# A change to a kernel

A Trainium2 kernel in raw Bass. Each change is traced through the code before it is run; then its result is given, and at the end why.

## The inputs

From the reference program:

~~~python
kernel_name = 'mk_metaformer_d2_conv_nhwc768_r4_fcccb0'
~~~

The reference program's inputs, by name, type and shape:

~~~text
x: float32 [8, 16, 16, 192]
L0_conv_qkv_w: float32 [576, 192]
L0_conv_qkv_b: float32 [576]
L0_conv_proj_w: float32 [192, 192]
L0_conv_proj_b: float32 [192]
L0_conv_rel_pos_h: float32 [27, 16]
L0_conv_rel_pos_w: float32 [27, 16]
L0_ffn_Wg: float32 [192, 8]
L0_ffn_bg: float32 [8]
L0_ffn_W1: float32 [8, 192, 768]
L0_ffn_b1: float32 [8, 768]
L0_ffn_W2: float32 [8, 768, 192]
L0_ffn_b2: float32 [8, 192]
L1_conv_qkv_w: float32 [144, 48]
L1_conv_proj_w: float32 [192, 192]
L1_conv_proj_b: float32 [192]
L1_ffn_gate_w: float32 [8, 192]
L1_ffn_w1: float32 [8, 192, 768]
L1_ffn_b1: float32 [8, 768]
L1_ffn_w2: float32 [8, 768, 192]
L1_ffn_b2: float32 [8, 192]
~~~

## The kernel

This version passes the check below. Parts that the changes do not touch are left out, as marked.

~~~python
from contextlib import ExitStack
import concourse.bass as bass
from concourse import mybir
F32 = mybir.dt.float32
F32R = mybir.dt.float32r
BF16 = mybir.dt.bfloat16
F16 = mybir.dt.float16
I32 = mybir.dt.int32
ALU = mybir.AluOpType
ACT = mybir.ActivationFunctionType
AX = mybir.AxisListType
P = 128
IMGS, SIDE, C = 8, 16, 192
# ... lines 14 to 18 left out
BT = T // BLKS
TPB = BT // P
NEG = -float(2 ** 30)
WS, NH, HD = 14, 12, 16
WA = WS * WS
WAH = WA // 2
# ... lines 25 to 27 left out
NB = 2 * NB1
PADS = 240
HG = 6
HC = 3
CPB = NH // HC
# ... lines 33 to 44 left out
SPU = 8
E, F, FT = 8, 768, 768 // P
SLOTS = 42
MT = (2 * T - E) // P + E
KA, KB = P, C - P
W1C, W2C = 2 * F, FT * C
LN_EPS = (1e-6, 1e-5, 1e-6, 1e-5)
def build(nc, a, out):
    ctx = ExitStack()
    with ctx:
# ... lines 55 to 58 left out
        def dram(name, shape):
            return nc.dram_tensor(name, shape, F32, kind="Internal").ap()
# ... lines 61 to 70 left out
        cst = sb("cst", [P, a["cst"].shape[1]])
# ... lines 72 to 81 left out
        rstd = sb("rstd", [P, BLKS, TPB])
        veps = sb("veps", [P, BLKS, TPB])
# ... lines 84 to 90 left out
        nm = sb("nm", [HC, 2, BT], F32R)
# ... lines 92 to 102 left out
        ps = ctx.enter_context(nc.psum_tensor("ps", [P, 8, 512], F32))
        at = 0
        CST, CST_AT = {}, {}
        for name, n in (("ident", 128), ("rev", E), ("lt", E * E), ("tok", TILES), ("iots", SLOTS), ("ones", 1), ("power", 1),
                        ("tri", P // 2), ("iot", P // 2), ("mask", 2 * TILES * E + E), ("slots", SLOTS // 2)):
            CST[name], CST_AT[name] = cst[:, at:at + n], at
            at += n
        ident = CST["ident"]
        trib, iotb, onesb, iotsb = (CST[n].bitcast(BF16) for n in ("tri", "iot", "ones", "slots"))
        maskb = CST["mask"].bitcast(BF16).rearrange("p (h n) -> p h n", h=2)
# ... lines 113 to 142 left out
        ck, cq, cpt = ar(9216, [BT]), ar(9728, [BT]), ar(10240, [PADS])
# ... lines 144 to 167 left out
        q0 = qq[:, :].rearrange("p (c h n) -> p c h n", c=CPB, h=HC)
        k0 = kk[:, :].rearrange("p (c h n) -> p c h n", c=CPB, h=HC)
        S = {}
        def s_(name):
            if name not in S:
                S[name] = sem(name)
            return S[name]
# ... lines 175 to 179 left out
        first, rest = range(1), range(1, BLKS)
        TURNS = [(0, first), (0, rest), (1, range(BLKS - 1)), (1, range(BLKS - 1, BLKS))]
        TURNS += [(2, range(b, b + 1)) for b in range(BLKS)]
        TURNS += [(3, range(b, b + 1)) for b in range(BLKS)]
        def turn_of(n, bs):
            return TURNS.index((n, bs)) + 1
        def ln_moments(v, n, bs):
            turn = turn_of(n, bs)
            for b in bs:
# ... lines 189 to 193 left out
            v.wait_ge(s_("ln_stats"), turn)
            for b in bs:
# ... lines 196 to 198 left out
            v.wait_ge(s_("ln_mv"), turn)
            nc.vector.tensor_scalar(veps[:, bs[0]:bs[-1] + 1], mv[:, bs[0]:bs[-1] + 1, :, 1], LN_EPS[n], None, ALU.add)\
                .then_inc(s_("ln_eps"), 1)
        def ln_power(pool, n, bs):
            pool.wait_ge(s_("ln_eps"), turn_of(n, bs))
# ... lines 204 to 219 stand in the diff
            v.wait_ge(s_("ln_step"), turn * 2)
            nc.vector.scalar_tensor_tensor(r, w, 1.5, r, ALU.add, ALU.mult).then_inc(s_("ln_rstd"), 1)
            v.wait_ge(s_("ln_rstd"), turn)
        def normalise_tile(to, b, j):
            return nc.vector.tensor_scalar(to, x_sb[:, b * TPB + j, :], mv[:, b, j, 0:1], rstd[:, b, j:j + 1],
                                           ALU.subtract, ALU.mult)
        def moe_normalise(v, l, bs):
            ln_refine(v, 1 + 2 * l, bs)
            for b in bs:
# ... lines 229 to 231 left out
        def block_scales(v, n, b):
            ln_refine(v, n, range(b, b + 1))
            nc.vector.scalar_tensor_tensor(offset[:, b], mv[:, b, :, 0], -1.0, rstd[:, b], ALU.mult, ALU.mult)\
                .then_inc(s_("ln_offset"), 1)
        def block_normalise(act, n, b):
# ... lines 237 to 239 left out
            for j in range(TPB):
                last = nc.scalar.activation(normed(n, b)[:, j, :], x_sb[:, b * TPB + j, :], ACT.Identity,
                                            bias=offset[:, b, j:j + 1], scale=rstd[:, b, j:j + 1])
            last.then_inc(s_("xn_ready" if n == 2 else "nx_ready"), 1)
        def ln_transpose(pe, b):
            pe.wait_ge(s_("xn_ready"), BLKS + b + 1)
# ... lines 246 to 295 left out
        def window_pieces(s):
            rest = s[:, 2 * WA:BT].rearrange("p (i n) -> p i n", i=2)
            return (s[:, 0:2 * WA].rearrange("p (i y x) -> p i y x", i=2, x=WS),
                    rest[:, :, 0:NBD].rearrange("p i (y x) -> p i y x", x=SIDE - WS),
                    rest[:, :, NBD:NB1].rearrange("p i (y x) -> p i y x", x=WS))
# ... lines 301 to 303 left out
        ST, SM, PV, MISC = 0, 2, 5, 6
        LOGITS = 4
        STEPS = CPB * HC
        AHEAD = 2 * HC
        HEADS = BLKS * NH
        GROUPS = HEADS // HP
        UNITS = 3
        FRONT = ("x0", "x1", "t0", "t2", "r0", "r1", "t1", "r2", "v0", "v1")
        EARLY = ("x0", "x1", "t0", "t2", "r0", "r1")
        def misc_uses():
# ... lines 314 to 324 stand in the diff
                    yield "v0", b + 1, at(6, 0), at(6, 0)
                    yield "v1", b + 1, at(9, 0), at(9, 0)
                if b + 2 < BLKS:
                    yield "x0", b + 2, at(3, 0), at(3, 0)
                    yield "x1", b + 2, at(4, 0), at(4, 0)
                    yield "t0", b + 2, at(5, 0), at(5, 0)
                    yield "t2", b + 2, at(7, 0), at(7, 0)
                    yield "r0", b + 2, at(7, 1), at(8, 1)
                    yield "r1", b + 2, at(9, 2), at(11, 0)
                for cc in range(CPB):
                    if b * CPB + cc + 1 < BLKS * CPB:
                        yield "m", b * CPB + cc + 1, at(3 * cc, 1), at(3 * cc, 1)
                yield "w0", b, at(6, 2), at(6, 2)
                yield "w1", b, at(10, 2), at(10, 2)
                yield "o0", b, at(13, 1), at(13, 1)
                yield "w2", b, at(14, 2), at(14, 2)
                yield "o1", b, at(15, 2), at(15, 2)
                yield "p0", b, at(16, 2), at(16, 2)
                yield "p1", b, at(17, 1), at(17, 1)
        FULL, EMPTIED, BEFORE, BANK = {}, {}, {}, {}
        emptied = {"act_emptied": 0, "dve_emptied": 0}
        for kind, b, start, end in sorted(misc_uses(), key=lambda use: use[3]):
            by = "act_emptied" if kind[0] in "xtro" else "dve_emptied"
            emptied[by] += 1
            FULL[kind, b], EMPTIED[kind, b] = len(FULL) + 1, (by, emptied[by])
        busy = [(-1, None)] * 8
        for kind, b, start, end in sorted(misc_uses(), key=lambda use: use[2]):
# ... lines 352 to 355 left out
            BANK[kind, b], BEFORE[kind, b] = bank, busy[bank][1]
            busy[bank] = (end, EMPTIED[kind, b])
        def ln0_normalise(v, b, half):
            if b >= 2 and half == 0:
                v.wait_ge(s_("misc_full"), FULL["x1", b - 2])
            for j in (2 * half, 2 * half + 1):
                last = normalise_tile(xn[:, b % 2, j, :], b, j)
            if half:
                last.then_inc(s_("xn_ready"), 1)
        def stores(kind):
            lo, hi = slice(0, H0), slice(H0, NH)
            q_hi, q_lo = slice(0, HD), slice(QLO, QLO + HD)
            k_hi, k_lo = slice(0, HD), slice(HD, 2 * HD)
            rh, rw = slice(QREL, QREL + WS), slice(QREL + WS, QREL + 2 * WS)
            lh, lw = slice(QRELLO, QRELLO + WS), slice(QRELLO + WS, QRELLO + 2 * WS)
            f = H0 * HD // 2
            return {"t0": ((qd, q_hi, lo, src_hi, 0, 0, P), (qd, q_lo, lo, src_lo, 0, 0, P)),
                    "t2": ((kd, k_hi, lo, src_hi, 2, 0, P), (kd, k_lo, lo, src_lo, 2, 0, P)),
                    "t1": ((qd, q_hi, hi, src_hi, 1, 0, f), (qd, q_lo, hi, src_lo, 1, 0, f),
                           (kd, k_hi, hi, src_hi, 1, f, P), (kd, k_lo, hi, src_lo, 1, f, P)),
                    "r0": ((qd, rh, lo, rel_hi, 0, 0, H0 * WS), (qd, lh, lo, rel_lo, 0, 0, H0 * WS)),
                    "r1": ((qd, rw, lo, rel_hi, 1, 0, H0 * WS), (qd, lw, lo, rel_lo, 1, 0, H0 * WS)),
                    "r2": ((qd, rh, hi, rel_hi, 2, 0, f - HD // 2), (qd, lh, hi, rel_lo, 2, 0, f - HD // 2),
                           (qd, rw, hi, rel_hi, 2, f, P - HD // 2), (qd, lw, hi, rel_lo, 2, f, P - HD // 2))}[kind]
        STORED = {"t0": "kept_a", "t2": "kept_a", "r0": "kept_a", "r1": "kept_a", "t1": "kept_b", "r2": "kept_b"}
# ... lines 381 to 386 stand in the diff
                sp.dma_start(w1b[:, e], a[f"w1b_{l}"][e]).then_inc(s_("w_in"), 16)
        def attn0_sync(sp):
            def load(b, cc):
                G = b * CPB + cc
                if b:
                    sp.wait_ge(s_("st_done"), (G - CPB + 1) * HC * UNITS)
                else:
                    sp.wait_ge(s_("k_rows"), cc + 1)
                sp.wait_ge(s_(f"kept_a{b}"), 8 * 16)
                if cc >= 2:
                    sp.wait_ge(s_(f"kept_b{b}"), 8 * 16)
                hs = slice(cc * HC, (cc + 1) * HC)
                for r, lo, hi in ((0, 0, 32), (R_DUP, 0, HD), (R_REL2, 32, QLO), (R_LO, QLO, QDROWS)):
                    sp.dma_start(q0[r:r + hi - lo, cc].bitcast(F32), qd[b, lo:hi, hs]).then_inc(s_(f"chunk_in{cc}"), 16)
                for r, lo in ((R_HI, 0), (R_DUP, HD), (R_LO, 0)):
                    sp.dma_start(k0[r:r + HD, cc].bitcast(F32), kd[b, lo:lo + HD, hs]).then_inc(s_(f"chunk_in{cc}"), 16)
            def minus_max(G):
                cc = G % CPB
# ... lines 405 to 410 stand in the diff
            minus_max(0)
            for b in range(BLKS):
                ahead = b + 1 < BLKS
                minus_max(b * CPB + 1)
# ... lines 415 to 419 left out
                minus_max(b * CPB + 3)
                if ahead:
                    load(b + 1, 2)
                    minus_max(b * CPB + 4)
# ... lines 424 to 433 stand in the diff
                if m < 2:
                    rows = P if m == 0 else P // 2
                    for o, s in zip(natural_pieces(qf[0:rows, m]), window_pieces(src_w[0:rows, m])):
                        last = nc.gpsimd.tensor_copy(o, s)
# ... lines 438 to 445 stand in the diff
                pool.wait_ge(s_(EMPTIED[kind, b][0]), EMPTIED[kind, b][1])
                nc.gpsimd.tensor_copy(rel_hi[0:rows, m], rel_w[0:rows, m]).then_inc(s_("rel_rounded"), 1)
# ... lines 448 to 458 stand in the diff
                    .then_inc(s_("q_rows"), 1)
            nc.gpsimd.memset(ot[KC:KC + 1, 0], 1.0).then_inc(s_("ot_ones"), 1)
            pool.wait_ge(s_("q_rows"), CPB + 1)
            pool.wait_ge(s_("ot_ones"), 1)
            for u in range(2):
                nc.gpsimd.memset(v0[u][:, :, :, HD:VW], 1.0).then_inc(s_("v_ones"), 1)
            nc.gpsimd.memset(vpad[:, :, HD:VW], 1.0).then_inc(s_("v_ones"), 1)
# ... lines 466 to 471 stand in the diff
                rel_split("r2", b)
                if b == 0:
                    pool.wait_ge(s_("small_in"), 16 * 13)
                    nc.gpsimd.tensor_copy(vpad[:, :, 0:HD], bv0[:].rearrange("p (h c) -> p h c", c=HD))\
                        .then_inc(s_("v_ones"), 1)
        def attn0_vector(v):
            def maxima(H, u):
                cc, j = H // HC % 2, H % HC
                v.wait_ge(s_("sm_done"), H * UNITS + u + 1)
                if u < 2:
                    m = nc.vector.tensor_reduce(mxa[0:WAH, cc, 2 * u:2 * u + 2, j],
                                                ps[0:WAH, SM + u, 0:2 * WA].rearrange("p (q n) -> p q n", q=2),
                                                AX.X, ALU.max)
                else:
                    m = nc.vector.tensor_reduce(mxb[0:NB, cc, j:j + 1], ps[0:NB, SM + u, 0:NB + PADS], AX.X, ALU.max)
                m.then_inc(s_("max_done"), 1)
            def minus(G):
                v.wait_ge(s_("misc_full"), FULL["m", G])
                nc.vector.tensor_scalar(nm[0:HC, G % 2, :], ps[0:HC, BANK["m", G], :], -1.0, None, ALU.mult)\
                    .then_inc(s_("dve_emptied"), 1)
            def values(b, g):
                v.wait_ge(s_("misc_full"), FULL[f"v{g}", b])
                bank, hs = BANK[f"v{g}", b], slice(g * HG, (g + 1) * HG)
# ... lines 495 to 501 left out
            def normalise(b, g):
# ... lines 503 to 507 left out
                o = ps[:, BANK[f"w{g}", b], :].rearrange("p (t h n) -> p t h n", t=TPB, h=HP)
                nc.vector.reciprocal(rc, o[:, :, :, HD]).then_inc(s_("rc_ready"), 1)
# ... lines 510 to 513 left out
            def residual(b, half):
                v.wait_ge(s_("misc_full"), FULL[f"p{half}", b])
                xs = x_sb[:, b * TPB + 2 * half:b * TPB + 2 * half + 2, :]
                nc.vector.tensor_tensor(xs, xs, ps[:, BANK[f"p{half}", b], 0:2 * C].rearrange("p (t c) -> p t c", t=2), ALU.add)\
                    .then_inc(s_("dve_emptied"), 1)
            for g in range(2):
                values(0, g)
# ... lines 521 to 528 stand in the diff
                        values(b + 1, 0)
                    if s == 9:
                        values(b + 1, 1)
            def slot_b(b, s):
                G = (b * STEPS + s) // HC
                if s % HC == 0 and G + 1 < BLKS * CPB:
                    minus(G + 1)
                if b and s == 5:
                    residual(b - 1, 1)
                if b + 2 < BLKS and s in (1, 2):
                    ln0_normalise(v, b + 2, s - 1)
                if b == BLKS - 1 and s == 7:
                    v.wait_ge(s_("misc_full"), max(FULL["x1", b], FULL["r2", b]))
# ... lines 542 to 551 left out
            for b in range(BLKS):
                for s in range(STEPS):
                    H = b * NH + s
                    for u in range(UNITS):
                        if H + AHEAD < HEADS:
                            maxima(H + AHEAD, u)
                        if u == 0 and H:
                            slot_c(b if s else b - 1, s - 1 if s else STEPS - 1)
# ... lines 560 to 567 left out
            v.wait_ge(s_(EMPTIED["p1", BLKS - 1][0]), EMPTIED["p1", BLKS - 1][1])
        def attn0_tensor(pe):
            mm = nc.tensor.matmul
            def bank_free(pe, kind, b):
                if BEFORE[kind, b]:
                    pe.wait_ge(s_(BEFORE[kind, b][0]), BEFORE[kind, b][1])
            def transposes(b, k):
                if k == 0:
                    pe.wait_ge(s_("xn_ready"), b + 1)
                bank_free(pe, f"x{k}", b)
                for j in range(TPB):
                    last = nc.tensor.transpose(ps[0:KC, BANK[f"x{k}", b], j * P:(j + 1) * P],
                                               xn[:, b % 2, j, k * KC:(k + 1) * KC], ident)
                last.then_inc(s_("misc_full"), 1)
            def queries_and_keys(b, m):
                pe.wait_ge(s_(EMPTIED["x1", b][0]), EMPTIED["x1", b][1])
                bank_free(pe, f"t{m}", b)
                for k in range(2):
                    last = mm(ps[:, BANK[f"t{m}", b], :], wqk0[:, k, m, :], xnTb[b % 2][:, k, :],
                              start=k == 0, stop=k == 1)
                last.then_inc(s_("misc_full"), 1)
            PIECES = (range(0, 3), range(3, 7), range(7, 10), range(10, WS))
            def relative(b, m, piece):
                bank = BANK[f"r{m}", b]
                if piece == 0:
                    pe.wait_ge(s_("qf_ready"), b * 2 + (2 if m == 2 else 1))
                    bank_free(pe, f"r{m}", b)
                for at in PIECES[piece]:
                    for w in range(2):
                        if m < 2 and w != m:
                            continue
                        rows, r0 = (P, 0) if m < 2 else (P // 2, w * (P // 2))
                        cols = H0 * WS if m < 2 else P // 2 if w == 0 else P // 2 - HD // 2
                        q = qf[0:rows, m // 2].rearrange("p (i y x) -> p i y x", i=2, y=SIDE)
                        o = ps[r0:r0 + cols, bank, :].rearrange("p (i y x) -> p i y x", i=2, y=SIDE)
                        if w == 0:
                            o, q = o[:, :, at::WS, :], q[:, :, at::WS, :]
                        else:
                            o, q = o[:, :, :, at::WS], q[:, :, :, at::WS]
                        last = mm(o, relt[w][0:rows, at, 0:cols], q, start=True, stop=True)
                if piece == 3:
                    last.then_inc(s_("misc_full"), 1)
            def values(b, g):
                bank_free(pe, f"v{g}", b)
                for k in range(5):
                    rows = NB if k == 4 else WAH
                    for kc in range(2):
                        last = mm(ps[0:rows, BANK[f"v{g}", b], k * KC:(k + 1) * KC],
                                  xnTb[b % 2][:, kc, k * WAH:k * WAH + rows],
                                  wv0[:, kc, g * KC:(g + 1) * KC], start=kc == 0, stop=kc == 1)
                last.then_inc(s_("misc_full"), 1)
            def scores_for_max(H, u):
                b, cc, j = H // NH, H // HC % CPB, H % HC
                if j == 0 and u == 0:
                    pe.wait_ge(s_(f"chunk_in{cc}"), (b + 1) * 7 * 16)
                n = H * UNITS + u
                if n >= 3:
                    pe.wait_ge(s_("max_done"), n - 2)
                q, k, p_ = q0[0:K_MAX, cc, j], k0[0:K_MAX, cc, j], pk[0:K_MAX, cc * HC + j]
                if u < 2:
                    for c in range(2):
                        at = u * WA + c * WAH
                        last = mm(ps[0:WAH, SM + u, c * WA:(c + 1) * WA], q[:, at:at + WAH], k[:, u * WA:(u + 1) * WA],
                                  start=True, stop=True)
                else:
                    mm(ps[0:NB, SM + u, 0:NB], q[:, 2 * WA:BT], k[:, 2 * WA:BT], start=True, stop=True)
                    last = mm(ps[0:NB, SM + u, NB:NB + PADS], q[:, 2 * WA:BT], p_, start=True, stop=True)
                last.then_inc(s_("sm_done"), 1)
            def scores(H, u):
                b, cc, j = H // NH, H // HC % CPB, H % HC
                if j == 0 and u == 0:
                    pe.wait_ge(s_(f"nm_in{cc}"), (b + 1) * 16)
                n = H * UNITS + u
# ... lines 641 to 643 left out
                q, k, p_ = q0[0:R_MAX + 1, cc, j], k0[0:R_MAX + 1, cc, j], pk[0:R_MAX + 1, cc * HC + j]
                if u < 2:
                    for c in range(2):
                        at = u * WA + c * WAH
                        last = mm(ps[0:WAH, bank, c * WA:(c + 1) * WA], k[:, at:at + WAH], q[:, u * WA:(u + 1) * WA],
                                  start=True, stop=True)
                else:
                    rhs = q[:, 2 * WA:BT]
                    mm(ps[0:NB, bank, 0:NB], k[:, 2 * WA:BT], rhs, start=True, stop=True)
                    for c in range(2):
                        last = mm(ps[0:NB, bank, (c + 1) * NB:(c + 2) * NB], p_[:, c * NB:(c + 1) * NB], rhs,
                                  start=True, stop=True)
                last.then_inc(s_("st_done"), 1)
            def values_product(n, part):
# ... lines 658 to 662 left out
                def out_rows(j):
                    return ps[32 * j:32 * j + VW, PV]
                for i in range(2 if part == 0 else 0):
                    for kc in range(2):
                        for j in range(HP):
                            mm(out_rows(j)[:, i * WA:(i + 1) * WA], v_[0:WAH, 2 * i + kc, g * HP + j],
                               pa[(n * HP + j) % EXPS][0:WAH, i, kc * WA:(kc + 1) * WA],
                               start=(i, kc) == (0, 0), stop=False, skip_group_check=True)
                for c in range(3 if part else 0):
                    for j in range(HP):
                        vs = v_[0:NB, 4, g * HP + j] if c == 0 else vpad[0:NB, g * HP + j]
                        last = mm(out_rows(j)[:, 2 * WA:BT], vs, pb[(n * HP + j) % EXPS][0:NB, c],
# ... lines 675 to 677 left out
            def token_major(b, g):
                bank_free(pe, f"w{g}", b)
                pe.wait_ge(s_("os_ready"), b * (NH // HP) + g + 1)
                for t in range(TPB):
                    last = nc.tensor.transpose(ps[:, BANK[f"w{g}", b], t * P:t * P + OROWS], osb[0:OROWS, t * P:(t + 1) * P],
                                               ident[0:OROWS, 0:OROWS])
                last.then_inc(s_("misc_full"), 1)
            def transposed_maxima(G):
                bank_free(pe, "m", G)
                pe.wait_ge(s_("max_done"), (G + 1) * HC * UNITS)
                for k in range(4):
                    nc.tensor.transpose(ps[0:HC, BANK["m", G], k * WAH:(k + 1) * WAH], mxa[0:WAH, G % 2, k, :],
                                        ident[0:WAH, 0:WAH])
                nc.tensor.transpose(ps[0:HC, BANK["m", G], 2 * WA:BT], mxb[0:NB, G % 2, :], ident[0:NB, 0:NB])\
                    .then_inc(s_("misc_full"), 1)
            def transposed_outputs(b, g):
                bank_free(pe, f"o{g}", b)
                pe.wait_ge(s_(EMPTIED[f"w{g + 1}", b][0]), EMPTIED[f"w{g + 1}", b][1])
                for t in range(TPB):
                    last = nc.tensor.transpose(ps[0:KC, BANK[f"o{g}", b], t * P:(t + 1) * P],
                                               o_tok[:, t, g * HG:(g + 1) * HG].rearrange("p h c -> p (h c)"), ident)
                last.then_inc(s_("misc_full"), 1)
            def projection(b, half):
                pe.wait_ge(s_(EMPTIED["o1", b][0]), EMPTIED["o1", b][1])
                bank_free(pe, f"p{half}", b)
                for u in range(2):
                    at = (2 * half + u) * P
                    for k in range(2):
                        last = mm(ps[:, BANK[f"p{half}", b], u * C:(u + 1) * C], ot[0:KC + 1 - k, k, at:at + P], wp[0][0:KC + 1 - k, k, :],
                                  start=k == 0, stop=k == 1)
                last.then_inc(s_("misc_full"), 1)
            filler = rt[:, 2304:2304 + BT]
            def keep_clock(bank, n):
                for _ in range(n):
                    mm(ps[:, bank, :], filler[:, 0:P], filler, start=True, stop=True)
            def relatives(b, m):
# ... lines 714 to 720 stand in the diff
            pe.wait_ge(s_("wqk_ready"), 3)
            queries_and_keys(0, 0)
            queries_and_keys(0, 2)
            pe.wait_ge(s_("rel_in"), 32)
            relatives(0, 0)
            relatives(0, 1)
            queries_and_keys(0, 1)
            keep_clock(BANK["r2", 0], 2)
            relatives(0, 2)
            pe.wait_ge(s_("small_in"), 16 * 13)
            for g in range(2):
                values(0, g)
# ... lines 733 to 750 stand in the diff
                if b + 1 < BLKS:
                    if s == 0:
                        queries_and_keys(b + 1, 1)
                    if s == 1:
                        relative(b + 1, 2, 1)
                    if s == 2:
                        relative(b + 1, 2, 3)
# ... lines 758 to 761 left out
                if b + 2 < BLKS:
# ... lines 763 to 766 left out
                    if s == 5:
                        queries_and_keys(b + 2, 0)
                    if s == 7:
                        queries_and_keys(b + 2, 2)
                    if s == 8:
                        relative(b + 2, 0, 2)
                    if s == 10:
                        relative(b + 2, 1, 1)
                    if s == 11:
                        relative(b + 2, 1, 3)
            def slot_b(b, s):
                G = (b * STEPS + s) // HC
                if s % HC == 0 and G + 1 < BLKS * CPB:
# ... lines 780 to 784 left out
                if b + 2 < BLKS:
                    if s == 7:
                        relative(b + 2, 0, 0)
                    if s == 8:
                        relative(b + 2, 0, 3)
                    if s == 10:
                        relative(b + 2, 1, 2)
            def slot_c(b, s):
                n = (b * STEPS + s) // HP - 1
                if n >= 0 and s % HP < 2:
                    values_product(n, s % HP)
                if b + 1 < BLKS:
                    if s == 0:
                        relative(b + 1, 2, 0)
                    if s == 1:
                        relative(b + 1, 2, 2)
                if b + 2 < BLKS:
                    if s == 7:
                        relative(b + 2, 0, 1)
                    if s == 9:
                        relative(b + 2, 1, 0)
# ... lines 806 to 815 left out
            for b in range(BLKS):
                for s in range(STEPS):
                    H = b * NH + s
                    for u, slot in enumerate((slot_a, slot_b, slot_c)):
                        if H + AHEAD < HEADS:
                            scores_for_max(H + AHEAD, u)
                        scores(H, u)
                        slot(b, s)
# ... lines 824 to 836 left out
            mm(ps[:, PV, :], ident, cst[:, 0:BT], start=True, stop=True)
            router_logits(pe, 0, 2)
        def attn0_scalar(act):
            def exponentials(H, u):
                n = H * UNITS + u
                act.wait_ge(s_("st_done"), n + 1)
                if H >= EXPS and u == 0:
                    act.wait_ge(s_("pv_done"), (H - EXPS) // HP + 1)
                if u < 2:
                    e = nc.scalar.activation(pa[H % EXPS][0:WAH, u], ps[0:WAH, ST + n % 2, 0:2 * WA], ACT.Exp)
                else:
                    e = nc.scalar.activation(pb[H % EXPS][0:NB],
                                             ps[0:NB, ST + n % 2, 0:3 * NB].rearrange("p (c n) -> p c n", c=3), ACT.Exp)
                e.then_inc(s_("exp_done"), 1)
            def copy_transposes(b, k):
                act.wait_ge(s_("misc_full"), FULL[f"x{k}", b])
                nc.scalar.activation(xnTb[b % 2][:, k, :], ps[0:KC, BANK[f"x{k}", b], :], ACT.Copy)\
                    .then_inc(s_("act_emptied"), 1)
            def round_heads(b, m):
# ... lines 856 to 858 left out
                bank = BANK[f"t{m}", b]
# ... lines 860 to 862 left out
            def copy_relative(b, m):
                rows = H0 * WS if m < 2 else P - HD // 2
                act.wait_ge(s_("misc_full"), FULL[f"r{m}", b])
                if b:
                    act.wait_ge(s_(f"kept_{'b' if m == 2 else 'a'}{b - 1}"), 8 * 16)
                for o, s in zip(window_pieces(rel_w[0:rows, m]), natural_pieces(ps[0:rows, BANK[f"r{m}", b], :])):
                    last = nc.scalar.activation(o, s, ACT.Copy)
                last.then_inc(s_("act_emptied"), 1)
            def copy_products(n):
                act.wait_ge(s_("pv_done"), n + 1)
                if n:
                    act.wait_ge(s_("misc_full"), FULL[f"w{(n - 1) % 3}", (n - 1) // 3])
                nc.scalar.activation(osb[0:OROWS], ps[0:OROWS, PV, :], ACT.Copy).then_inc(s_("os_ready"), 1)
            def copy_outputs(b, g):
                act.wait_ge(s_("misc_full"), FULL[f"o{g}", b])
                nc.scalar.activation(ot[0:KC, g, :], ps[0:KC, BANK[f"o{g}", b], :], ACT.Copy).then_inc(s_("act_emptied"), 1)
# ... lines 879 to 895 stand in the diff
            for cc in range(2, CPB):
                key_rows(cc)
            for k in range(2):
                copy_transposes(1, k)
# ... lines 900 to 906 stand in the diff
                        round_heads(b + 1, 1)
                    if s == 2:
                        copy_relative(b + 1, 2)
                if b + 2 < BLKS:
# ... lines 911 to 918 left out
                    if s == 11:
                        copy_relative(b + 2, 1)
            def slot_b(b, s):
                if b and s == 1:
                    copy_outputs(b - 1, 0)
                if b + 2 < BLKS and s == 8:
                    copy_relative(b + 2, 0)
            def slot_c(b, s):
                n = (b * STEPS + s) // HP - 1
# ... lines 928 to 930 left out
                    copy_outputs(b - 1, 1)
            for b in range(BLKS):
                for s in range(STEPS):
                    H = b * NH + s
# ... lines 935 to 940 stand in the diff
                    slot_b(b, s)
            copy_outputs(BLKS - 1, 0)
            copy_products(GROUPS - 1)
            nx_copy(act, 0, 0)
# ... lines 945 to 950 left out
        COLS = 2 * TILES
        def hidden(r, f):
            return ps[:, 2 * r + f % 2, f // 2 * P:(f // 2 + 1) * P]
        def tripled(eng, body):
            for r in range(3):
                body(0, r, r == 0, False)
            with eng.Fori(1, TRIPS - 1) as trip:
# ... lines 958 to 983 left out
        def moe_vector(v, l):
# ... lines 985 to 1000 left out
            slot = tmp(COLS, E)
# ... lines 1002 to 1023 left out
            for k, (src, value) in enumerate(((logits, top), (masked, second))):
                step(vec.tensor_reduce(value, src, AX.X, ALU.max))
                step(vec.tensor_tensor(place, src, per_token(value), ALU.is_equal))
# ... lines 1027 to 1044 left out
            step(vec.tensor_tensor(slot, ps[:, RANKS, 0:COLS * E].rearrange("p (c e) -> p c e", e=E), per_column(base),
                                   ALU.add))
            step(vec.tensor_tensor(slot, slot, hot_flat, ALU.mult))
            step(vec.tensor_reduce(pos, slot, AX.X, ALU.add))
# ... lines 1049 to 1080 left out
            step(vec.reciprocal(gw[:, 0], total))
# ... lines 1082 to 1084 left out
            if l == 1:
                step(vec.tensor_tensor(total, gw[:, 0], gw[:, 1], ALU.add))
                step(vec.tensor_scalar(total, total, 1e-9, None, ALU.add))
                step(vec.reciprocal(total, total))
# ... lines 1089 to 1106 left out
            def body(trip, r, first, last):
                n = n0 + trip * 3 + r
                if not (last and r >= 1):
                    expert_weights(n + 2, trip + (r > 0), (r + 2) % 3, not (first and r == 0))
                if not (last and r == 2):
                    gathered(n + 1)
                if not (first and r == 0):
# ... lines 1114 to 1139 left out
        def moe_tensor(pe, l):
            n0 = l * MT
            mm = nc.tensor.matmul
# ... lines 1143 to 1145 left out
            else:
                nx_transpose(pe, l, 0)
                for b in range(BLKS):
                    if b + 1 < BLKS:
                        nx_transpose(pe, l, b + 1)
                    mm(ps[:, 5, 0:BT // 2], ident, cst[:, 0:BT // 2], start=True, stop=True)
# ... lines 1152 to 1154 left out
            for h in range(2):
                last = mm(ps[:, TOTALS, h:h + 1], flat[:, h * P:(h + 1) * P], onesb[:, 0:1], start=True, stop=True)
            last.then_inc(s_("totals_mm"), 1)
            mm(ps[:, RANKS, 0:COLS * E], trib, flat, start=True, stop=False, skip_group_check=True)
            pe.wait_ge(s_("totals_out"), l + 1)
            for h in range(2):
                last = mm(ps[:, RANKS, 0:COLS * E + E], totb[:, h], maskb[:, h], start=False, stop=h == 1,
                          skip_group_check=True)
            last.then_inc(s_("ranks_mm"), 1)
            for _ in range(6):
                mm(ps[:, 0, :], ident, cst[:, 0:BT], start=True, stop=True)
            for c in range(COLS):
# ... lines 1167 to 1169 left out
                last = mm(ps[:, TABLES, k * SLOTS:(k + 1) * SLOTS], rowhot[:, c], ids[:, c],
                          start=c % TILES == 0, stop=c % TILES == TILES - 1)
            last.then_inc(s_("tables_mm"), 1)
            for _ in range(4):
                mm(ps[:, 0, :], ident, cst[:, 0:BT], start=True, stop=True)
# ... lines 1175 to 1187 left out
            def body(trip, r, first, last_):
# ... lines 1189 to 1194 left out
                for f in range(FT):
                    rows = slice(f % 2 * KB, (f % 2 + 1) * KB)
# ... lines 1197 to 1230 left out
        def moe_pool(pool, l):
            def held(kind, before):
                pool.wait_ge(s_(f"held{kind}"), before)
                nc.gpsimd.tensor_tensor(credit[0:1, 12 + kind:13 + kind], credit[0:1, 0:1], credit[0:1, 0:1], ALU.add)\
                    .then_inc(s_(f"held{kind}"), 1)
# ... lines 1236 to 1252 left out
            for b in range(BLKS):
# ... lines 1254 to 1259 left out
                rows = xnd[l][b * BT:(b + 1) * BT].rearrange("(t p) c -> p t c", p=P)
                for cols, src in ((slice(0, C), slice(0, C)), (slice(C, 2 * P), slice(KA, C))):
                    pool.dma_start(rows[:, :, cols], normed(1, b)[:, :, src]).then_inc(s_(f"xn_kept{b % 2}"), 16)
# ... lines 1263 to 1278 left out
        QPIX = QR * SIDE
# ... lines 1280 to 1283 left out
        TERMS = 6
# ... lines 1285 to 1312 left out
        SCORES, SUMS = ((6, 7), (0, 1), (4, 5)), (2, 6, 0)
# ... lines 1314 to 1319 left out
        def store_qkv(eng, phase):
            for k in range(STORES):
                unit, n = STORES * phase + k, ((2 - phase) * STORES + k) * UNIT
                eng.wait_ge(s_("qkv_staged"), 2 * unit + 2)
                eng.dma_start(qkvd[:, n:n + UNIT].rearrange("c n g x -> c n (g x)"), stage[:, unit])\
                    .then_inc(s_(f"qkv_out{phase}"), 16)
        def load_qkv(eng, i, t):
            d = DIL[i]
            dst = (q1, k1, v1)[t]
            src = qkvd[:, (i * 3 + t) * SPU:(i * 3 + t + 1) * SPU].rearrange("c b g x -> (b g) c x")
            edge = d if t else 0
            for quarter in range(4):
# ... lines 1332 to 1334 left out
                to = dst[i][quarter * 32:(quarter + 1) * 32, :, row:row + hi - lo, :]
# ... lines 1336 to 1377 left out
        def attn1_vector(v):
# ... lines 1379 to 1406 left out
            def weights(i):
# ... lines 1408 to 1411 left out
                vec.reciprocal(sm1[i], sm1[i]).then_inc(s_("norm"), 1)
# ... lines 1413 to 1416 left out
            def value_product(i, n, to):
                x0, w = columns(DIL[i], NEIGH[n][1])
                weight = sc[i][:, n * QPIX:(n + 1) * QPIX].rearrange("p (y x) -> p y x", x=SIDE)[:, :, x0:x0 + w]
                return vec.tensor_tensor(in_columns(to, i, n), shifted(v1, i, n),
# ... lines 1421 to 1475 left out
        def attn1_tensor(pe):
            mm = nc.tensor.matmul
            for b in range(BLKS):
                ln_transpose(pe, b)
            for t in range(2 * QKV_UNITS):
# ... lines 1481 to 1486 left out
                for g in range(2):
                    at = (2 * pair + g) * BT + image * PIX
                    last = mm(ps[0:KC, 4 + pair, g * PIX:(g + 1) * PIX], wqkv1[:, u % 3, :], xnT_v[:, u // 3, at:at + PIX],
                              start=True, stop=True)
                last.then_inc(s_("qkv_mm"), 1)
            def channel_sums(i):
# ... lines 1493 to 1495 left out
                for col in range(3):
                    pe.wait_ge(s_("qk_prod"), 3 * pos + col + 1)
                    to = ps[:, SCORES[pos][col // 2], col % 2 * 3 * QPIX:(col % 2 + 1) * 3 * QPIX]
                    for c in range(HD):
                        last = mm(to.rearrange("p (n x) -> p n x", n=3), ident, prod[:, 3 * col:3 * col + 3, c, :],
# ... lines 1501 to 1503 left out
            def neighbour_sums(i):
                pos = position(i)
                terms = [n // 3 for n in range(NN)] if pos == 0 else [n // 2 for n in range(6)]
                for k, col in enumerate(terms):
# ... lines 1508 to 1511 left out
                    for half in range(2):
                        cs = slice(half * HD // 2, (half + 1) * HD // 2)
                        src = term[m % TERMS][:, cs].rearrange("p c (y x) -> p (c y) x", x=SIDE)[:, :, x0:x0 + w]
                        dst = ps[:, SUMS[pos] + half, :].rearrange("p (r x) -> p r x", x=SIDE)[:, :, x0:x0 + w]
                        last = mm(dst, ident, src, start=k == 0, stop=k == len(terms) - 1, skip_group_check=True)
# ... lines 1517 to 1545 left out
            for _ in range(12):
                nc.tensor.matmul(ps[:, 4, :], ident, cst[:, 0:BT], start=True, stop=True)
# ... lines 1548 to 1602 left out
                nx_copy(act, 1, b)
        @block.sync
        def _(sp):
            def load_x(b):
                sp.dma_start(x_sb[:, b * TPB:(b + 1) * TPB, :],
# ... lines 1608 to 1620 stand in the diff
            sp.dma_start(kq[0:R_MAX + 1], a["kb0"]).then_inc(s_("pad_in"), 16)
            small = [(wv0[:], "wv0"), (bv0[:], "bv0"), (wqkv1[:], "wqkv1")]
            for l in range(2):
                small += [(wp[l][0:KC], f"wp{l}"), (wg[l][:], f"wg{l}"), (bg[l][:], f"bg{l}"), (b1s[l][:], f"b1_{l}")]
            small += [(wp[0][KC:KC + 1, 0], "bp0"), (wp[1][KC:KC + 1, 0], "bp1")]
# ... lines 1626 to 1632 left out
                sp.wait_ge(s_("combined"), BLKS + b + 1)
                sp.dma_start(out[b * BT:(b + 1) * BT].rearrange("(t p) c -> p t c", p=P),
                             x_sb[:, b * TPB:(b + 1) * TPB]).then_inc(s_("out"), 16)
            sp.wait_ge(s_("out"), 16 * BLKS)
        @block.vector
# ... lines 1638 to 1652 stand in the diff
            v.wait_ge(s_("pad_step"), 1)
            nc.vector.tensor_copy(kx[0:R_MAX + 1].bitcast(F32R), kq[0:R_MAX + 1]).then_inc(s_("pad_step"), 1)
            v.wait_ge(s_("pad_step"), 2)
            nc.vector.tensor_tensor(kx[R_DUP:R_DUP + HD].bitcast(F32R), kq[R_DUP:R_DUP + HD], kx[R_DUP:R_DUP + HD],
                                    ALU.subtract).then_inc(s_("pad_step"), 1)
# ... lines 1658 to 1661 left out
            ln_refine(v, 0, rest)
            ln0_normalise(v, 1, 0)
            ln0_normalise(v, 1, 1)
# ... lines 1665 to 1689 left out
INPUTS = ["x", "cst", "wqk0", "bqk0", "kb0", "cq", "ck", "cpad", "relh", "relw", "wv0", "bv0", "wqkv1", "wp0", "bp0", "wg0", "bg0",
# ... lines 1691 to 1698 left out
def layout(i):
# ... lines 1700 to 1705 left out
    def rows(b):
# ... lines 1707 to 1715 left out
    o["wv0"], o["bv0"] = halves(w[2 * C:].T), rows(b[2 * C:])
# ... lines 1717 to 1729 left out
    o["wg0"], o["bg0"] = halves(i["L0_ffn_Wg"]), rows(i["L0_ffn_bg"])
    o["wg1"], o["bg1"] = halves(i["L1_ffn_gate_w"].T), np.zeros((P, E), f)
    for l, n in enumerate((("L0_ffn_W1", "L0_ffn_b1", "L0_ffn_W2", "L0_ffn_b2"),
# ... lines 1733 to 1738 left out
        o[f"b2_{l}"] = rows(i[n[3]])
# ... lines 1740 to 1745 left out
    def key_rows(k, hot):
        k[R_REL1:R_REL1 + HD], k[R_REL2:R_REL2 + 2 * WS - HD] = hot[:HD], hot[HD:]
        k[R_RELLO:R_RELLO + 2 * WS] = hot
        k[R_MAX] = 1
    cq, ck, cp = np.zeros((P, BT), f), np.zeros((P, BT), f), np.zeros((P, PADS), f)
    key_rows(ck, hot)
    py, px = np.divmod(np.arange(WA), WS)
# ... lines 1753 to 1755 left out
    key_rows(cp, hot)
    edge = SIDE - WS
    for n in range(2):
        for m in range(1, 4):
# ... lines 1760 to 1762 left out
            ck[r, 2 * WA:] = ~mine[2 * WA:]
            cp[r, :WA] = ((px < edge) | (m == 2)) & ((py < edge) | (m == 1))
            cp[r, WA:] = 1
    o["cq"], o["ck"], o["cpad"] = cq, ck, cp
# ... lines 1767 to 1776 left out
    o["cst"] = np.concatenate([
        np.eye(P, dtype=f), np.tile((E - e).astype(f), (P, 1)), np.tile((e[None, :] < e[:, None]).astype(f).reshape(-1), (P, 1)),
# ... lines 1779 to 1782 left out
def kernel(**inputs):
# ... lines 1784 to 1788 left out
    aps = {k: nc.dram_tensor(f"in_{k}", v.shape, mybir.dt.from_np(v.dtype), kind="ExternalInput").ap()
           for k, v in arrays.items()}
    out = nc.dram_tensor("out_x", [T, C], F32, kind="ExternalOutput").ap()
# ... lines 1792 to 1796 left out
~~~

## The check

Each version is built for the chip and then run in the instruction-level simulator with its race detector on. The run must end, and the outputs must be finite and agree with the reference within bounds. A version can fail by a data race, a semaphore race, a deadlock, NaN or inf, wrong values, a read of memory that it has not written, or a refusal by the build. The simulator fills memory that was never written with NaN and refuses most reads of bytes that still belong to an earlier tile. The race detector takes semaphore waits and drains, with what follows from them, as order. Queue order serves between TensorE's matmuls and transposes, except in the row-tile case below; on another engine it does not order a compute instruction's write after an earlier compute instruction's read, whatever the distance. It also counts as data races, when nothing orders them, two engines on one PSUM bank and 32-partition quadrant, reads included; two matmuls from different row tiles of one tiling mode into one bank and quadrant; and two Pool instructions in which different Q7 cores both read or both write the same 16 partitions, the cores being counted from each operand's start partition. A wait on an engine's compute instruction covers its earlier compute instructions. Most reads of SBUF or PSUM bytes last written under another tensor's name are refused, padding included.

## Change 1, to the kernel above

~~~diff
--- before.py
+++ after.py
@@ -204,16 +204,10 @@
             nc.gpsimd.tensor_tensor(rstd[:, bs[0]:bs[-1] + 1], veps[:, bs[0]:bs[-1] + 1],
                                     CST["power"].unsqueeze(2).broadcast_to([P, len(bs), TPB]), ALU.pow)\
                 .then_inc(s_("ln_root"), 1)
-        def ln_sqrt(act, n, bs):
-            act.wait_ge(s_("ln_eps"), turn_of(n, bs))
-            nc.scalar.activation(rstd[:, bs[0]:bs[-1] + 1], veps[:, bs[0]:bs[-1] + 1], ACT.Sqrt).then_inc(s_("ln_root"), 1)
         def ln_refine(v, n, bs):
             r, w, e = (t[:, bs[0]:bs[-1] + 1] for t in (rstd, newton, veps))
             turn = turn_of(n, bs)
             v.wait_ge(s_("ln_root"), turn)
-            if n == 0:
-                nc.vector.reciprocal(r, r).then_inc(s_("ln_inverse"), 1)
-                v.wait_ge(s_("ln_inverse"), turn)
             nc.vector.scalar_tensor_tensor(w, r, -0.5, r, ALU.mult, ALU.mult).then_inc(s_("ln_step"), 1)
             v.wait_ge(s_("ln_step"), turn * 2 - 1)
             nc.vector.tensor_tensor(w, w, e, ALU.mult).then_inc(s_("ln_step"), 1)
@@ -314,11 +308,11 @@
             for n, kind in enumerate(FRONT):
                 yield kind, 0, n, n
             for n, kind in enumerate(EARLY):
-                yield kind, 1, 10 + n, 10 + n
-            yield "m", 0, 16, 16
+                yield kind, 1, 10 + 2 * n, 10 + 2 * n
+            yield "m", 0, 19, 19
             for b in range(BLKS):
                 def at(s, slot):
-                    return 20 + (b * STEPS + s) * 3 + slot
+                    return 30 + (b * STEPS + s) * 3 + slot
                 if b + 1 < BLKS:
                     yield "t1", b + 1, at(0, 0), at(0, 0)
                     yield "r2", b + 1, at(0, 2), at(2, 0)
@@ -381,6 +375,10 @@
         SPLIT = ("t0", "t2", "r0", "r1", "t1", "r2")
         def split_at(kind, b):
             return b * len(SPLIT) + SPLIT.index(kind) + 1
+        def store(eng, kind, b):
+            for to, rows, heads, src, m, p0, p1 in stores(kind):
+                eng.dma_start(to[b, rows, heads].rearrange("r h n -> h r n"), src[p0:p1, m].bitcast(F32))\
+                    .then_inc(s_(f"{STORED[kind]}{b}"), 16)
         def first_matrices(sp, l, lo, hi):
             for e in range(lo, hi):
                 sp.dma_start(w1a[:, e], a[f"w1a_{l}"][e]).then_inc(s_("w_in"), 16)
@@ -405,6 +403,9 @@
                 sp.wait_ge(s_(EMPTIED["m", G][0]), EMPTIED["m", G][1])
                 sp.dma_start(q0[R_MAX:R_MAX + 1, cc].bitcast(F32), nm[0:HC, G % 2, :].bitcast(F32))\
                     .then_inc(s_(f"nm_in{cc}"), 16)
+            for kind in ("t0", "t2", "r0", "r1"):
+                sp.wait_ge(s_("split"), split_at(kind, 0))
+                store(sp, kind, 0)
             sp.wait_ge(s_("q_rows"), CPB + 1)
             for cc in range(CPB):
                 load(0, cc)
@@ -424,10 +425,6 @@
                     load(b + 1, 3)
             first_matrices(sp, 0, 0, E)
         def attn0_pool(pool):
-            def store(kind, b):
-                for to, rows, heads, src, m, p0, p1 in stores(kind):
-                    pool.dma_start(to[b, rows, heads].rearrange("r h n -> h r n"), src[p0:p1, m].bitcast(F32))\
-                        .then_inc(s_(f"{STORED[kind]}{b}"), 16)
             def heads_split(kind, b):
                 m = int(kind[1])
                 pool.wait_ge(s_(EMPTIED[kind, b][0]), EMPTIED[kind, b][1])
@@ -438,8 +435,9 @@
                     last.then_inc(s_("qf_ready"), 1)
                 nc.gpsimd.tensor_tensor(src_lo[:, m], src_w[:, m], src_hi[:, m].bitcast(F32), ALU.subtract)\
                     .then_inc(s_("split"), 1)
-                pool.wait_ge(s_("split"), split_at(kind, b))
-                store(kind, b)
+                if b or STORED[kind] == "kept_b":
+                    pool.wait_ge(s_("split"), split_at(kind, b))
+                    store(pool, kind, b)
             def rel_split(kind, b):
                 m = int(kind[1])
                 rows = H0 * WS if m < 2 else P - HD // 2
@@ -448,11 +446,15 @@
                 pool.wait_ge(s_("rel_rounded"), b * 3 + {"r0": 1, "r1": 2, "r2": 3}[kind])
                 nc.gpsimd.tensor_tensor(rel_lo[0:rows, m], rel_w[0:rows, m], rel_hi[0:rows, m].bitcast(F32),
                                         ALU.subtract).then_inc(s_("split"), 1)
-                pool.wait_ge(s_("split"), split_at(kind, b))
-                store(kind, b)
+                if b or STORED[kind] == "kept_b":
+                    pool.wait_ge(s_("split"), split_at(kind, b))
+                    store(pool, kind, b)
             nc.gpsimd.memset(q0[32:64].bitcast(F32), 0.0).then_inc(s_("q_rows"), 1)
+            pool.wait_ge(s_("cst_in"), 16)
+            pool.wait_ge(s_("q_rows"), 1)
+            ln_power(pool, 0, first)
             pool.wait_ge(s_("cq_in"), 16)
-            pool.wait_ge(s_("q_rows"), 1)
+            pool.wait_ge(s_("xn_ready"), 1)
             for cc in range(CPB):
                 nc.gpsimd.tensor_copy(q0[KC:R_MAX + 1, cc],
                                       cq[KC:R_MAX + 1].unsqueeze(1).broadcast_to([R_MAX + 1 - KC, HC, BT]))\
@@ -466,6 +468,8 @@
             for b in range(BLKS):
                 heads_split("t0", b)
                 heads_split("t2", b)
+                if b == 0:
+                    ln_power(pool, 0, rest)
                 rel_split("r0", b)
                 rel_split("r1", b)
                 heads_split("t1", b)
@@ -521,8 +525,8 @@
             for H in range(AHEAD):
                 for u in range(UNITS):
                     maxima(H, u)
-                if H == HC:
-                    minus(0)
+                    if (H, u) == (HC, 0):
+                        minus(0)
             def slot_a(b, s):
                 if b + 1 < BLKS:
                     if s == 6:
@@ -714,7 +718,7 @@
                 for piece in range(4):
                     relative(b, m, piece)
             pe.wait_ge(s_("filler_ready"), 1)
-            keep_clock(BANK["r2", 0], 9)
+            keep_clock(BANK["r2", 0], 7)
             pe.wait_ge(s_("cst_in"), 16)
             for k in range(2):
                 transposes(0, k)
@@ -733,18 +737,26 @@
             for k in range(2):
                 transposes(1, k)
             queries_and_keys(1, 0)
-            queries_and_keys(1, 2)
-            relatives(1, 0)
-            relatives(1, 1)
             pe.wait_ge(s_(EMPTIED["v1", 0][0]), EMPTIED["v1", 0][1])
             pe.wait_ge(s_("pk_ready"), 1)
             pe.wait_ge(s_(EMPTIED["r1", 0][0]), EMPTIED["r1", 0][1])
+            def between(H, u):
+                if (H, u) == (0, 2):
+                    queries_and_keys(1, 2)
+                if H == 2 and u < 2:
+                    relative(1, 0, u)
+                if (H, u) == (HC, 0):
+                    transposed_maxima(0)
+                if H == HC and u:
+                    relative(1, 0, u + 1)
+                if H == HC + 1 and u < 2:
+                    relative(1, 1, u)
+                if H == HC + 2 and u < 2:
+                    relative(1, 1, u + 2)
             for H in range(AHEAD):
                 for u in range(UNITS):
                     scores_for_max(H, u)
-                    mm(ps[:, PV, 0:2 * P], trib, maskb[:, 0, 0:2 * P], start=True, stop=True)
-                if H == HC:
-                    transposed_maxima(0)
+                    between(H, u)
             pe.wait_ge(s_("v_ones"), 4)
             pe.wait_ge(s_("ot_ones"), 1)
             def slot_a(b, s):
@@ -879,17 +891,15 @@
             def key_rows(cc):
                 nc.scalar.activation(k0[0:R_MAX + 1, cc], ck[0:R_MAX + 1].unsqueeze(1).broadcast_to([R_MAX + 1, HC, BT]),
                                      ACT.Copy).then_inc(s_("k_rows"), 1)
-            act.wait_ge(s_("ck_in"), 16)
-            for cc in range(2):
-                key_rows(cc)
-            ln_sqrt(act, 0, first)
             for k in range(2):
                 copy_transposes(0, k)
             act.wait_ge(s_("wqk_ready"), 3)
             round_heads(0, 0)
-            ln_sqrt(act, 0, rest)
             round_heads(0, 2)
             copy_relative(0, 0)
+            act.wait_ge(s_("ck_in"), 16)
+            for cc in range(2):
+                key_rows(cc)
             copy_relative(0, 1)
             round_heads(0, 1)
             copy_relative(0, 2)
@@ -900,7 +910,6 @@
             round_heads(1, 0)
             round_heads(1, 2)
             copy_relative(1, 0)
-            copy_relative(1, 1)
             def slot_a(b, s):
                 if b + 1 < BLKS:
                     if s == 0:
@@ -935,6 +944,8 @@
                     exponentials(H, 0)
                     if H:
                         slot_c(b if s else b - 1, s - 1 if s else STEPS - 1)
+                    else:
+                        copy_relative(1, 1)
                     exponentials(H, 1)
                     slot_a(b, s)
                     exponentials(H, 2)
@@ -1608,13 +1619,13 @@
                              a["x"].rearrange("(t p) c -> p t c", p=P)[:, b * TPB:(b + 1) * TPB, :])\
                     .then_inc(s_(f"x_in{b}"), 16)
             load_x(0)
-            sp.dma_start(ck, a["ck"]).then_inc(s_("ck_in"), 16)
+            sp.dma_start(cst[:], a["cst"]).then_inc(s_("cst_in"), 16)
             sp.dma_start(wqk0, a["wqk0"]).then_inc(s_("wqk_in"), 16)
             sp.dma_start(bqk0[:], a["bqk0"]).then_inc(s_("wqk_in"), 16)
-            sp.dma_start(cst[:], a["cst"]).then_inc(s_("cst_in"), 16)
             sp.dma_start(cq[KC:R_MAX + 1], a["cq"][KC:R_MAX + 1]).then_inc(s_("cq_in"), 16)
             for i, name in enumerate(("relh", "relw")):
                 sp.dma_start(relt[i], a[name]).then_inc(s_("rel_in"), 16)
+            sp.dma_start(ck, a["ck"]).then_inc(s_("ck_in"), 16)
             for b in range(1, BLKS):
                 load_x(b)
             sp.dma_start(cpt[0:R_MAX + 1], a["cpad"][0:R_MAX + 1]).then_inc(s_("pad_in"), 16)
@@ -1638,15 +1649,15 @@
         def _(v):
             nc.vector.memset(rt[:, 2304:2304 + BT], 1.0).then_inc(s_("filler_ready"), 1)
             ln_moments(v, 0, first)
+            ln_refine(v, 0, first)
+            ln0_normalise(v, 0, 0)
+            ln0_normalise(v, 0, 1)
             v.wait_ge(s_("wqk_in"), 32)
             keys = wqk0.rearrange("p k m n -> p k (m n)")[:, :, P + P // 2:]
             nc.vector.tensor_scalar(keys, keys, HD ** -0.5, None, ALU.mult).then_inc(s_("wqk_ready"), 1)
             nc.vector.tensor_scalar(bqk0[P // 2:P, 1:2], bqk0[P // 2:P, 1:2], HD ** -0.5, None, ALU.mult)\
                 .then_inc(s_("wqk_ready"), 1)
             nc.vector.tensor_scalar(bqk0[:, 2:3], bqk0[:, 2:3], HD ** -0.5, None, ALU.mult).then_inc(s_("wqk_ready"), 1)
-            ln_refine(v, 0, first)
-            ln0_normalise(v, 0, 0)
-            ln0_normalise(v, 0, 1)
             ln_moments(v, 0, rest)
             v.wait_ge(s_("pad_in"), 32)
             nc.vector.tensor_scalar(kq[0:R_MAX + 1], kq[0:R_MAX + 1], HD ** -0.5, None, ALU.mult).then_inc(s_("pad_step"), 1)
~~~

### Trace

1. The diff, in order.
   - `ln_sqrt` goes. `ln_refine` loses the reciprocal and `ln_inverse`, which touches `rstd` and `ln_root`.
   - `misc_uses`: EARLY starts and ends become `10 + 2 * n`, `"m", 0` becomes 19, and the loop base becomes 30. This feeds FULL, EMPTIED, BEFORE and BANK.
   - `store` becomes shared and takes an engine. SP stores t0, t2, r0, r1 of block 0. Pool keeps t1 and r2 of block 0 and every later block (`split`, `kept_a0`).
   - Pool gains `cst_in`, `ln_power(pool, 0, first)` and a wait `xn_ready` 1, then `ln_power(pool, 0, rest)` after t0 and t2 of block 0.
   - Vector: `minus(0)` moves to just after `maxima(3, 0)`.
   - PE: 7 clock matmuls instead of 9. `queries_and_keys(1, 2)`, the pieces of r0 and r1 for block 1, and `transposed_maxima(0)` move into `between`. The filler matmul to bank PV goes.
   - ACT: `key_rows` 0 and 1 come later, and `copy_relative(1, 1)` moves after `exponentials(0, 0)`.
   - SP input order changes, and Vector normalises block 0 before it scales the keys.

2. The LN path. Does the root arrive in the form that `ln_refine` expects? The left-out lines hold the values of `CST["power"]`. The printed refinement `w = -0.5*r*r`, then `*e`, then `(w+1.5)*r` needs r near e^-0.5. The same `ln_power` feeds `ln_refine` for n ≥ 1, where no reciprocal stood. `ln_root` is incremented by Pool for turn 1 and for turn 2, and Pool has waited `cst_in` 16 before reading `cst`. The operands are all SBUF, so Pool may use them.

3. Is there a cycle through `pool.wait_ge(s_("xn_ready"), 1)`? Pool issues the power for turn 1 first. Vector waits `ln_root` 1, refines, and runs `ln0_normalise(v, 0, 1)`, giving `xn_ready` 1. Nothing on that path waits for `q_rows` beyond the memset. For turn 2, Pool first needs t0 and t2 of block 0 emptied by ACT. ACT needs `wqk_ready` 3, and Vector issues those three before `ln_moments(v, 0, rest)`. No cycle shows in the printed lines.

4. SP stores for block 0. The waits are `split` 1, 2, 3, 4 for t0, t2, r0, r1, in the order Pool makes them. The counts for `kept_a0` are 2+2+2+2 = 8 DMAs, so 128, matching `8 * 16`. For `kept_b0`, t1 gives 4 and r2 gives 4, also 128. Does a later rewrite of `rel_w` wait for block 0's reads? `copy_relative` with b = 1 waits `kept_a0` at 128, and Pool's `rel_hi` rewrite for block 1 waits on that ACT copy through EMPTIED. The matching ACT lines for `round_heads` are left out.

5. FULL numbers come from sorting by end. Block 0's FRONT has ends 0 to 9, so FULL is 1 to 10. Block 1's ends are x0 10, x1 12, t0 14, t2 16, r0 18, r1 20, and `"m", 0` is 19. The order is therefore x0 11, x1 12, t0 13, t2 14, r0 15, m 16, r1 17. The next uses start at 30.

6. PE increments of `misc_full` must come in that same order. Block 0 in code order is x0, x1, t0, t2, r0, r1, t1, r2, v0, v1: 1 to 10. Then come x0, x1 and t0 of block 1: 11, 12, 13. In the AHEAD loop, with HC = 3 and six heads:
   - (0,2): `queries_and_keys(1, 2)` makes `misc_full` 14, which is t2, as numbered.
   - (2,0), (2,1): `relative(1, 0, 0)` and `(1, 0, 1)`, with no increment, since only `if piece == 3` increments.
   - (3,0): `transposed_maxima(0)`, whose last transpose increments: 15.
   - (3,1): `relative(1, 0, 2)`, with no increment.
   - (3,2): `relative(1, 0, 3)` increments: 16.
   - (4,0), (4,1), (5,0), (5,1): r1 pieces 0, 1, 2, 3, reaching 17.
   The actual order is t2, m, r0, r1, while FULL has t2, r0, m, r1. m and r0 are exchanged.

7. What does each consumer see? ACT's `copy_relative(1, 0)` runs `act.wait_ge(s_("misc_full"), FULL["r0", 1])`, which is 15. That value is supplied by m at (3,0). At that point r0's bank holds pieces 0 and 1 only (rows at 0 to 6 of `PIECES`), and PE still has pieces 2 and 3 to write. ACT then reads `ps[0:rows, BANK["r0", 1], :]` whole while PE may be writing the same bank and quadrants.

8. Does any other wait in ACT order that read after piece 3? Before it ACT waits for t0 and t2 fullness (13 and 14, in lines left out but numbered by FULL) and `kept_a0` at 128. The latter follows from block 0 stores, not from block 1's relatives. PE's `misc_full` 16 is waited for by nobody in front of that copy. A wait satisfied by the 15th increment covers PE only up to `transposed_maxima(0)`. The later matmuls of `relative(1, 0, 2)` and `(1, 0, 3)` are unordered with the read. The Trainium skill's PSUM page also makes a TensorE write against a ScalarE read of one bank and quadrant a collision.

9. Does a deadlock come sooner? Vector's `minus(0)` waits 16, met only by r0's piece 3 at (3,2). PE needs, for n = 10, `max_done` 8, and for n = 11, `max_done` 9. Vector has passed `maxima(3, 0)`, which is 10. `transposed_maxima(0)` needs `max_done` 9, also met. PE reaches piece 3, so `minus(0)` goes on, late but safely.

10. Could `bank_free(pe, "m", 0)` wait on the emptying of r0, which would close a cycle? That depends on the bank choice in the left-out lines 352 to 355. r0's entry with end 18 is the most recent use, so a choice of the least recently used bank would avoid it, but the printed lines do not show the rule. This remains only a possibility.

11. The remaining places. ACT's emptying order is x0, x1, t0, t2, r0, r1, t1, r2, then block 1's x0, x1, t0, t2, r0, r1. It agrees with EMPTIED, since m is emptied by Vector. `copy_relative(1, 1)` waits 17, supplied by r1 at (5,1), before any `scores`, so `exponentials(0, 0)` in front of it does not block. `key_rows` still increments `k_rows` in the order cc = 0 to 3. PV no longer gets a filler write in the AHEAD loop, and `values_product` starts its own group there.

12. Weighing. The mismatch of steps 5 to 8 holds on every schedule, because order is taken from the semaphore value and 15 belongs to m. It is met at block 1's r0 copy, before any output exists. Partial or wrong relative terms would follow as values, yet the unordered PSUM access comes first. The hang of step 10 is less likely. The forecast is a data race between ACT's `copy_relative(1, 0)` and PE's last pieces of r0.

Verdict before the run: it fails with a data race (chance of passing: 4 in 100).

### Result

The version failed with a data race.

~~~text
PsumBankConflict: PSUM bank conflict (core 0): Activation READ(ps) and the earlier PE WRITE(ps) both use PSUM bank 6, partitions 0-31, and nothing orders them: the earlier instruction is PE instruction #154 and engine Activation is only synchronized with PE instructions through #143.
Prior Instruction I-2712 :  PE Matmult out=[dt.float32@ps_set+3280:[[4096, 112], [256, 2], [1, 16]]] in=[dt.float32@xnT_set+2256:[[4096, 128], [256, 2], [1, 16]], dt.float32@arena_set+19576:[[21504, 128], [1, 112]]] start_tensor_calc=True stop_tensor_calc=True tile_size=(128, 128) tile_position=(0, 0)  update:S[misc_full]++1
Current Instruction I-6719 : ACT Activation wait:S[kept_a0]>=128 out=[dt.float32@arena_set+7680:[[21504, 112], [1, 392]]] in=[dt.float32@ps_set+3072:[[4096, 112], [256, 2], [16, 14], [1, 14]], 0, 1, 0] func=ActivationFunctionType.Copy 
~~~

## Trying a fix

Steps 6 to 8 found it. ACT's `copy_relative(1, 0)` is synchronized through PE #143, the last maxima transpose, while #154 ends piece 3 of r0 in bank 6. `"m", 0` at 19 must sort between t2 at 16 and r0 at 18; 17 keeps PE's interleaving and the early `minus(0)`.

~~~diff
--- before.py
+++ after.py
@@ -310,5 +310,5 @@
             for n, kind in enumerate(EARLY):
                 yield kind, 1, 10 + 2 * n, 10 + 2 * n
-            yield "m", 0, 19, 19
+            yield "m", 0, 17, 17
             for b in range(BLKS):
                 def at(s, slot):
~~~

FULL becomes t2 14, m 15, r0 16, r1 17, exactly PE's increment order, so the r0 copy waits for piece 3 and `minus(0)` for the transposes. The new risk is the left-out bank choice: r0's first pieces precede m, so the two need different banks. A least recently used choice likely gives m the bank of t0 and r0 that of t2, both emptied without waiting for m. A hidden second fault weighs less. Chance of passing: 86 in 100.

The patched version passed the check.

The run confirms the patched version in the check; it was not run on a chip. The patch cures the fault: ACT's wait now counts r0's last matmul. No printed wait is added and nothing of the change is given up. The bank choice in the forecast is a guess at left-out lines.

## Why change 1 failed

The rule, from the code: `misc_full` is one counter, so no `FULL` number may be lower than the place of that use's increment among PE's increments, and `FULL` comes from sorting by end. A number that is too high makes its reader wait longer, as 16 did for `minus(0)`, and is safe where it closes no cycle. Before the change PE ran `relatives(1, 0)` and `relatives(1, 1)` whole ahead of the score loop, and `"m", 0` at 16 sorted after both.

A chip would be exposed too: ACT may read unfinished columns.

The trace in hindsight. The forecast was right. Steps 5 and 6 decided it, by setting the sort by end beside PE's order of increments; steps 7 and 8 named the very pair in the message. Step 10 rested on the left-out bank choice, and step 2 on the unseen values of `CST["power"]`. The message settles step 10: ACT reached its copy with a later matmul of r0 as an earlier PE write, so PE had got past `transposed_maxima(0)` without hanging. The patched version's pass settles step 2 for the check.

To carry over. When work that increments a shared counter is moved or split into pieces, list the increments in issue order and compare them with the table of wait values. A piecewise use counts where its last piece increments, not where it starts.
